# Transformer block: layer norm, masked attention, quantised convolutional feed-forward network

A Trainium2 kernel in raw Bass for eight cores, and a series of changes to it. Each change is traced through the code, then its result is given.

The kernel places all semaphores by hand: each engine runs its own instruction list, and `wait_ge` on counted increments orders one list against another. The first phase normalises 16 row tiles, transposes them, projects q, k and v, and walks 512 attention steps of `scores`, an exponential and `pv`, while the vector engine also quantises the feed-forward weights and the activations. The second phase projects the attention output, runs `mm1` for four blocks of 512 tokens by 32 feature chunks, applies a three-tap `conv` and SiLU, rounds the scaled activations in `rnd`, and accumulates them in `mm2_pair`. `step_at` tells the tensor, vector and sync lists which second matmul step goes with which `mm1` unit, and `finals` adds the result to the residual before it is stored. Small rings limit how far the engines may drift apart: three `u_sb` slots, 52 `h_act` slots, four `hq` slots and six `w2q_sb` slots.

## The inputs

The reference program's inputs, by name, type and shape, before any split over the cores:

~~~text
L0_attn_x: float32 [8, 2048, 1024]
L0_attn_wq_w: float32 [1024, 1024]
L0_attn_wq_b: float32 [1024]
L0_attn_wk_w: float32 [1024, 1024]
L0_attn_wk_b: float32 [1024]
L0_attn_wv_w: float32 [1024, 1024]
L0_attn_wv_b: float32 [1024]
L0_attn_wo_w: float32 [1024, 1024]
L0_attn_wo_b: float32 [1024]
L0_ffn_w1: float32 [4096, 1024]
L0_ffn_conv_w: float32 [4096, 1, 3]
L0_ffn_conv_b: float32 [4096]
L0_ffn_w2: float32 [1024, 4096]
~~~

## The kernel

This version passes the check below. Parts that the changes do not touch are left out, as marked.

~~~python
import numpy as np
import ml_dtypes
from contextlib import ExitStack
import concourse.bass as bass
import concourse.mybir as mybir
from concourse.bass_utils import run_bass_kernel_spmd
from concourse.alu_op_type import AluOpType as OP
F32 = mybir.dt.float32
BF16 = mybir.dt.bfloat16
FP8 = mybir.dt.float8e4
I32 = mybir.dt.int32
RSEED = float(0x5F3759DF)
AF = mybir.ActivationFunctionType
AX = mybir.AxisListType.X
T, C, H, DH, DF = 2048, 1024, 16, 64, 4096
NT = T // 128
NCH = C // 128
NJC = DF // 128
NHP = H // 2
QB = 512
NQB = T // QB
TBS = 512
NTB = T // TBS
M32 = 12582912.0
M64 = 6755399441055744.0
EPS = 1e-5
# ... lines 27 to 29 left out
NP = 5
NB1 = 4
def _build():
    nc = bass.Bass("TRN2", target_bir_lowering=False)
    def din(name, shape, dt=F32):
        return nc.dram_tensor(name, list(shape), dt, kind="ExternalInput").ap()
# ... lines 36 to 45 left out
    out_d = nc.dram_tensor("out", [T, C], F32, kind="ExternalOutput").ap()
    w1q_d = nc.dram_tensor("w1q_stage", [NJC // 2, 128, 2048], FP8, kind="Internal").ap()
    w2q_d = nc.dram_tensor("w2q_stage", [NJC // 2, 128, 2048], FP8, kind="Internal").ap()
    res_d = nc.dram_tensor("res_stage", [T, C], F32, kind="Internal").ap()
    st = ExitStack()
    E = st.enter_context
    semn, cnt = {}, {}
    def sem(name):
        if name not in semn:
            semn[name] = E(nc.semaphore(name))
            cnt[name] = 0
        return semn[name]
    def inc(name, by=1):
        sem(name); cnt[name] += by
        return cnt[name]
    def val(name):
        sem(name); return cnt[name]
    identf = E(nc.sbuf_tensor("identf_s", [128, 128], F32))
    identb = E(nc.sbuf_tensor("identb_s", [128, 128], BF16))
    ones128 = E(nc.sbuf_tensor("ones128_s", [128, 128], F32))
    bqc = E(nc.sbuf_tensor("bqc", [128, 8], F32))
    bkc = E(nc.sbuf_tensor("bkc", [128, 8], F32))
    bvc = E(nc.sbuf_tensor("bvc", [128, 8], F32))
    cws = E(nc.sbuf_tensor("cws", [128, 96], F32))
    cwe = E(nc.sbuf_tensor("cwe_s", [128, 192], F32))
    cbc = E(nc.sbuf_tensor("cbc", [128, 32], F32))
    meff = E(nc.sbuf_tensor("meff", [128, 1], F32))
    meffneg = E(nc.sbuf_tensor("meffneg", [128, 1], F32))
    keep = E(nc.sbuf_tensor("keep", [128, 16], F32))
    negm = E(nc.sbuf_tensor("negm", [128, 16], F32))
    rstd = E(nc.sbuf_tensor("rstd", [128, 16], F32))
    nmr = E(nc.sbuf_tensor("nmr", [128, 16], F32))
    mvar = E(nc.sbuf_tensor("mvar", [128, 2 * 16], F32))
    mvv = mvar.ap().rearrange("p (t k) -> p t k", k=2)
    ln_w = E(nc.sbuf_tensor("ln_w", [128, 4 * 2], F32))
    shc = E(nc.sbuf_tensor("shc", [128, 16], F32))
    bst = E(nc.sbuf_tensor("bst", [128, 2 * 12], F32))
    wsum = E(nc.sbuf_tensor("wsum", [128, 2 * 32], F32))
    sw = E(nc.sbuf_tensor("sw", [128, 2], F32))
    mw = E(nc.sbuf_tensor("mw", [128, 2], F32))
    tiny = E(nc.sbuf_tensor("tiny", [128, 16], F32))
    mx4 = E(nc.sbuf_tensor("mx4", [128, 4], F32))
    rc4 = E(nc.sbuf_tensor("rc4", [128, 4], F32))
    rden = E(nc.sbuf_tensor("rden", [128, 8], F32))
    xqT = E(nc.sbuf_tensor("xqT", [128, NCH * 2048], BF16))
    xqTv = xqT.ap().rearrange("p (c t) -> p c t", c=NCH)
    att = ExitStack()
    A = att.enter_context
    xnT = A(nc.sbuf_tensor("xnT", [128, NCH * 2048], BF16))
    xnTv = xnT.ap().rearrange("p (c t) -> p c t", c=NCH)
    wv_sb = A(nc.sbuf_tensor("wv_sb", [128, 2 * 4096], BF16))
    wqk = A(nc.sbuf_tensor("wqk", [128, 4 * 1024], BF16))
    g_xh = nc.sbuf_tensor("xhead", [128, 8 * 1024], F32); xh = g_xh.__enter__()
    g_xh.__exit__(None, None, None)
    ctx = A(nc.sbuf_tensor("ctx", [128, NCH * 2048], BF16))
    ctxv = ctx.ap().rearrange("p (c t) -> p c t", c=NCH)
    strm = A(nc.sbuf_tensor("strm", [128, 4 * 1024], F32))
    g_z8 = nc.sbuf_tensor("z8", [128, 4 * 1024], FP8); z8 = g_z8.__enter__()
    g_z8.__exit__(None, None, None)
    qbuf = A(nc.sbuf_tensor("qbuf", [128, 2 * 1024], BF16))
    kT = A(nc.sbuf_tensor("kroll", [128, 2 * 2048], BF16))
    kTv = kT.ap().rearrange("p (s t) -> p s t", s=2)
    qz = A(nc.sbuf_tensor("qz", [128, 4 * 1024], BF16))
    v_sb = A(nc.sbuf_tensor("v_sb", [128, NT * H * 65], BF16))
    v_v = v_sb.ap().rearrange("p (t h d) -> p t h d", t=NT, h=H)
    probs = A(nc.sbuf_tensor("probs", [128, NP * 1024], BF16))
    cn = A(nc.sbuf_tensor("cn", [128, 2 * 512], BF16))
    cnv = cn.ap().rearrange("p (s q d) -> p s q d", s=2, q=4)
    psV = A(nc.psum_tensor("psV", [128, 1024], F32))
    psQ = A(nc.psum_tensor("psQ", [128, 1024], F32))
    psS = A(nc.psum_tensor("psS", [128, 2048], F32))
    blk = E(nc.Block())
    def on(engname, fn):
        getattr(blk, engname)(fn)
    def w_src(ch):
        if ch < W1CH:
            r, h = ch // 4, ch % 4
            return w1_d[r * 128:(r + 1) * 128, h * 1024:(h + 1) * 1024]
        return w2_d[(ch - W1CH) * 128:(ch - W1CH + 1) * 128, :]
    NW = W1CH + W2CH
    NIT = NHP * NQB
    NSTEP = NIT * NT
    HS = NT - 5
# ... lines 129 to 190 left out
    for step in range(HS, NSTEP):
        cap = cap_full if step < 25 * NT else cap_less
        credit = min(credit + cap[step % NT], 4.0)
        while credit > 0.3:
# ... lines 195 to 204 left out
            if nxt == n_pieces[cur[0]]:
                ends.append(step)
                kinds.append(cur[0])
                cur = None
    assert cur is None and not wait_list, (cur, wait_list)
    first_z = min(i for i in range(NSTEP) for e in step_strm[i] if e[0] == "z")
    done_at = {jb: step for step in range(NSTEP) for jb, p in step_pieces[step]}
# ... lines 212 to 221 left out
    NJOB = len(jobs)
    J_QKV = max(n for n, j in enumerate(jobs) if j[0] in "kqv") + 1
    J_X = max(n for n, j in enumerate(jobs) if j[0] == "x") + 1
# ... lines 225 to 228 left out
    def slot(j):
        n = jidx[j] % 2
        return psQ[:, n * 512:(n + 1) * 512]
    loads = [e for e in strm_items if e[0] in "wxz"]
    lidx = {e: n for n, e in enumerate(loads)}
    def strm_slot(e):
        b = lidx[e] % 4
        return strm[:, b * 1024:(b + 1) * 1024]
# ... lines 237 to 268 left out
    WQST = 16 * (NW // 4)
    def a_gload(g):
# ... lines 271 to 273 left out
        gv = [0]
        def dep(instr):
            instr.then_inc(sem("gv"), 1)
            gv[0] += 1
            g.wait_ge(sem("gv"), gv[0])
        def rsqrt(p):
# ... lines 280 to 292 left out
            g.tensor_tensor(nmr[:, cols], negm[:, cols], rstd[:, cols],
                            OP.mult).then_inc(sem("ln_s"), 1)
        for p in range(NT // 2):
            rsqrt(p)
# ... lines 297 to 319 left out
    def a_scalar_consts(s):
        s.dma_start(out=identb[:], in_=idb_d[:]).then_inc(sem("cstb"), 16)
        for dst, src in [(bqc[:], bq_d[:]), (bkc[:], bk_d[:])]:
            s.dma_start(out=dst, in_=src).then_inc(sem("cstq"), 16)
    on("scalar", a_scalar_consts)
    CST = 16 * 6
    def a_scalar(s):
# ... lines 327 to 344 left out
        def exps(i):
# ... lines 346 to 349 left out
            s.activation(out=probs[:, (i % NP) * 1024:(i % NP + 1) * 1024],
                         in_=psS[:, b * 1024:(b + 1) * 1024],
                         func=AF.Exp, scale=0.125, bias=-B0).then_inc(sem("p_e"), 1)
        for i in range(NT):
            norm(i)
# ... lines 355 to 362 left out
    def a_tensor(t):
        t.wait_ge(sem("cstb"), 16)
        def tile_transpose(i):
            t.wait_ge(sem("ln_x"), i + 1)
            b = i % 2
            for half in range(2):
                if i >= 1:
                    t.wait_ge(sem("ln_e"), 2 * i + half - 1)
                for j in range(4):
                    c = 4 * half + j
                    o = 1024 + half * 512 + j * 128
                    mm = t.matmul(psS[:, o:o + 128],
                                  qbuf[:, b * 1024 + c * 128:b * 1024 + (c + 1) * 128],
                                  identb[:], start=True, stop=True)
                mm.then_inc(sem("ln_t"), 1)
        def piece(job, p):
            kind, a, b = job
            if p == 0 and jidx[job] >= 2:
                t.wait_ge(sem("pq_ev"), jidx[job] - 1)
            ps = slot(job)
            if kind == "k":
# ... lines 384 to 418 left out
            else:
                t.wait_ge(sem("ws_r"), 1)
                mm = t.matmul(ps[:, 0:2], ones128[:], tiny[:, 2:4], start=True, stop=True)
            if p == last_piece[kind]:
                mm.then_inc(sem("pq_pe"), 1)
        def scores(g):
            it, kc = divmod(g, NT)
            hp = it // NQB
            if 1 <= g < HS:
                t.wait_ge(sem("p_e"), g)
            elif g == HS:
                t.wait_ge(sem("ln_e"), 2 * NT)
            elif g > HS:
                t.wait_ge(sem("p_e"), g - 1)
            b = 0 if g < HS else g % 2
            if kc == 0:
                t.wait_ge(sem("pq_ev"), jidx[("q", it, 0)] + 1)
            if it % NQB == 0 and kc % 4 == 0:
                t.wait_ge(sem("pq_ev"), jidx[("k", hp, kc // 4)] + 1)
            for hh in range(2):
                mm = t.matmul(psS[:, b * 1024 + hh * 512:b * 1024 + (hh + 1) * 512],
                              kTv[:, hp % 2, kc * 128:(kc + 1) * 128],
                              qz[:, (it % 4) * 1024 + hh * 512:(it % 4) * 1024 + (hh + 1) * 512],
                              start=True, stop=True)
            mm.then_inc(sem("p_s"), 1)
        def pv(g):
            it, kc = divmod(g, NT)
            hp = it // NQB
            t.wait_ge(sem("p_e"), g + 1)
            if it % NQB == 0:
                t.wait_ge(sem("pq_ev"), jidx[("v", kc, hp // 2)] + 1)
            for hh in range(2):
                if kc == 0 and it >= 1:
                    t.wait_ge(sem("cn_w"), 2 * (it - 1) + hh + 1)
                for qt in range(4):
                    o = (g % NP) * 1024 + hh * 512 + qt * 128
                    mm = t.matmul(psV[:, hh * 512 + qt * 65:hh * 512 + (qt + 1) * 65],
                                  probs[:, o:o + 128], v_v[:, kc, 2 * hp + hh, :],
                                  start=(kc == 0 and qt == 0), stop=(kc == NT - 1),
                                  skip_group_check=True)
            mm.then_inc(sem("p_pv"), 1)
        for i in range(NT + 1):
            if i < NT:
                tile_transpose(i)
            if i >= 7:
                pv(i - 7)
            for job in head_after[i]:
                for p in range(8):
                    piece(job, p)
            if i >= 5:
                scores(i - 5)
        for i in range(HS, NSTEP):
            if i + 1 < NSTEP:
                scores(i + 1)
            for job, p in step_pieces[i]:
                piece(job, p)
            for g in pv_at[i]:
# ... lines 476 to 479 left out
    def a_vector(v):
        v.memset(tiny[:, 4:5], 1.0).then_inc(sem("p0v"), 1)
        v.wait_ge(sem("p0v"), 1)
        v.tensor_scalar(tiny[:, 0:1], tiny[:, 4:5], 2.0 ** -30, 1.0,
                        OP.add, OP.subtract).then_inc(sem("p0v"), 1)
        v.wait_ge(sem("p0v"), 2)
        v.tensor_scalar(tiny[:, 1:2], tiny[:, 0:1], 2.0 ** 30, None,
                        OP.mult).then_inc(sem("p0v"), 1)
        v.wait_ge(sem("p0v"), 3)
        v.tensor_scalar(meff[:], tiny[:, 1:2], M64, M32,
                        OP.mult, OP.add).then_inc(sem("p0v"), 1)
        v.wait_ge(sem("p0v"), 4)
        v.tensor_scalar(meffneg[:], meff[:], -1.0, None, OP.mult).then_inc(sem("p0v"), 1)
        v.wait_ge(sem("p0v"), 5)
        dv = [0]
        def dep(instr):
            instr.then_inc(sem("dv"), 1)
            dv[0] += 1
        def stats(i):
            b = i % 8
            c = lambda j, k: bst[:, (i % 2) * 12 + j:(i % 2) * 12 + k]
            xt = xh[:, b * 1024:(b + 1) * 1024]
            v.wait_ge(sem(f"x_l{b}"), 16 * (i // 8 + 1))
            v.bn_stats(c(0, 6), xt[:, 0:512])
            dep(v.bn_stats(c(6, 12), xt[:, 512:1024]))
            v.wait_ge(sem("dv"), dv[0])
            dep(v.bn_aggr(mvar[:, 2 * i:2 * i + 2], c(0, 12)))
            v.wait_ge(sem("dv"), dv[0])
            v.tensor_scalar(keep[:, i:i + 1], xt[:, 0:1], mvar[:, 2 * i:2 * i + 1], 0.0,
                            OP.subtract, OP.not_equal).then_inc(sem("ln_v"), 1)
        def evac(job):
            kind, a, b = job
            ps = slot(job)
            v.wait_ge(sem("pq_pe"), jidx[job] + 1)
            if kind == "k":
                if a >= 2:
                    v.wait_ge(sem("p_s"), 64 * (a - 1))
                v.tensor_scalar(kTv[:, a % 2, b * 512:(b + 1) * 512], ps, bkc[:, a:a + 1], None,
                                OP.add).then_inc(sem("pq_ev"), 1)
            elif kind == "q":
                hp, o = a // NQB, (a % 4) * 1024
                if a == 0:
                    v.wait_ge(sem("qz0"), 1)
                if a >= 4:
                    v.wait_ge(sem("p_s"), NT * (a - 3))
                v.tensor_scalar(qz[0:64, o:o + 512], ps[0:64, :], bqc[0:64, hp:hp + 1], None,
                                OP.add)
                v.tensor_scalar(qz[64:128, o + 512:o + 1024], ps[64:128, :],
                                bqc[64:128, hp:hp + 1], None, OP.add).then_inc(sem("pq_ev"), 1)
            elif kind == "v":
                v.tensor_scalar(v_v[:, a, 4 * b:4 * b + 4, 0:64],
                                ps[:, 0:256].rearrange("p (h d) -> p h d", h=4),
                                keep[:, a:a + 1], None, OP.mult)
                v.tensor_copy(v_v[:, a, 4 * b:4 * b + 4, 64:65],
                              keep[:, a:a + 1].unsqueeze(1).to_broadcast([128, 4, 1])
                              ).then_inc(sem("pq_ev"), 1)
            elif kind == "t":
                hp, qb = a // NQB, a % NQB
                v.tensor_scalar(ctxv[:, hp, qb * 512:(qb + 1) * 512], ps, bvc[:, hp:hp + 1], None,
                                OP.add).then_inc(sem("pq_ev"), 1)
            elif kind == "x":
                v.tensor_copy(xqTv[:, 4 * b:4 * b + 4, a * 128:(a + 1) * 128],
                              ps.rearrange("p (c t) -> p c t", c=4)).then_inc(sem("pq_ev"), 1)
            else:
                v.tensor_scalar(mw[:], ps[:, 0:2], 1.0 / (C * DF), 1e-5,
                                OP.mult, OP.max).then_inc(sem("pq_ev"), 1)
                v.wait_ge(sem("pq_ev"), jidx[job] + 1)
                v.reciprocal(sw[:], mw[:])
                v.tensor_scalar(cws[:], cws[:], mw[:, 0:1], None, OP.mult)
                v.tensor_scalar(cwe[:], cwe[:], mw[:, 0:1], None,
                                OP.mult).then_inc(sem("wmv"), 1)
        def norm(it):
            s2 = it % 2
            v.wait_ge(sem("p_pv"), NT * (it + 1))
            if it >= 2:
                v.wait_ge(sem("pq_pe"), jidx[("t", it - 2, 0)] + 1)
            for hh in range(2):
                acc_v = psV[:, hh * 512:hh * 512 + 260].rearrange("p (q d) -> p q d", q=4)
                dep(v.reciprocal(rden[:, 4 * hh:4 * hh + 4], acc_v[:, :, 64:65].rearrange(
                    "p q d -> p (q d)")))
            for hh in range(2):
                acc_v = psV[:, hh * 512:hh * 512 + 260].rearrange("p (q d) -> p q d", q=4)
                v.wait_ge(sem("dv"), dv[0] - 1 + hh)
                v.tensor_tensor(cnv[:, s2, :, hh * 64:(hh + 1) * 64], acc_v[:, :, 0:64],
                                rden[:, 4 * hh:4 * hh + 4].unsqueeze(2).to_broadcast([128, 4, 64]),
                                OP.mult).then_inc(sem("cn_w"), 1)
        def strm_wait(e):
            n = lidx[e]
            v.wait_ge(sem(f"sm_l{n % 4}"), 16 * (n // 4 + 1))
        def strm_task(kind, n, part):
# ... lines 570 to 573 left out
            elif kind == "x":
                xt = strm_slot((kind, n))
                if part == 0:
                    strm_wait((kind, n))
                    v.tensor_scalar(xt, xt, negm[:, n:n + 1], rstd[:, n:n + 1],
                                    OP.add, OP.mult).then_inc(sem("xq_a"), 1)
                elif part == 1:
                    v.wait_ge(sem("xq_a"), 2 * n + 1)
                    dep(v.reduce_max(tiny[:, 5:6], xt, axis=AX, apply_absolute_value=True))
                elif part == 2:
                    v.wait_ge(sem("dv"), dv[0])
                    dep(v.tensor_scalar(tiny[:, 6:7], tiny[:, 5:6], 1e-5, None, OP.max))
                    v.wait_ge(sem("dv"), dv[0])
                    v.tensor_scalar(tiny[:, 7:8], tiny[:, 6:7], 1.0 / 127.0, None, OP.mult)
                    dep(v.reciprocal(tiny[:, 8:9], tiny[:, 6:7]))
                    v.wait_ge(sem("dv"), dv[0])
                    dep(v.tensor_scalar(tiny[:, 9:10], tiny[:, 8:9], 127.0, None, OP.mult))
                else:
                    v.wait_ge(sem("dv"), dv[0])
                    v.tensor_scalar(xt, xt, tiny[:, 9:10], meff[:, 0:1],
                                    OP.mult, OP.add).then_inc(sem("xq_a"), 1)
                    v.wait_ge(sem("xq_a"), 2 * n + 2)
                    if n < 2:
                        v.wait_ge(sem("ln_t"), 2 * NT)
                    else:
                        v.wait_ge(sem("pq_pe"), jidx[("x", n - 2, 1)] + 1)
                    xqv = v.tensor_scalar(qbuf[:, (n % 2) * 1024:(n % 2 + 1) * 1024], xt,
# ... lines 601 to 603 left out
            elif kind == "m":
                v.wait_ge(sem("sm_done"), lidx[("w", NW - 1)] + 1)
                v.reduce_sum(tiny[:, 2:3], wsum[:, 0:W1CH], axis=AX)
                v.reduce_sum(tiny[:, 3:4], wsum[:, W1CH:NW], axis=AX).then_inc(sem("ws_r"), 1)
            else:
                wt = strm_slot((kind, n))
                if part == 0:
                    strm_wait((kind, n))
                    v.wait_ge(sem("wmv"), 1)
                    sc = sw[:, 0:1] if n < W1CH else sw[:, 1:2]
                    v.tensor_scalar(wt, wt, sc, 1.0, OP.mult, OP.min).then_inc(sem("wz"), 1)
                elif part == 1:
                    v.wait_ge(sem("wz"), 2 * n + 1)
                    v.tensor_scalar(wt, wt, -1.0, meff[:, 0:1],
                                    OP.max, OP.add).then_inc(sem("wz"), 1)
                else:
                    v.wait_ge(sem("wz"), 2 * n + 2)
                    if n < 4:
                        v.wait_ge(sem("pq_pe"), J_X)
                    else:
                        v.wait_ge(sem(f"wqst{n % 4}"), 16 * (n // 4))
                    v.tensor_scalar(z8[:, (n % 4) * 1024:(n % 4 + 1) * 1024], wt,
                                    meffneg[:, 0:1], None, OP.add, saturate=False).then_inc(
                                        sem("wqv"), 1)
                    v.engine_nop().then_inc(sem("sm_done"), 1)
        for i in range(NT + 4):
            if i < NT:
                stats(i)
            if i == 4:
                v.wait_ge(sem("cstq"), 16 * 2)
            if 3 <= i:
                for job in head_after[i - 3]:
                    evac(job)
        v.wait_ge(sem("cst"), CST)
        for i in range(HS, NSTEP):
            it, s = divmod(i, NT)
            if s == 1 and it >= 1:
                norm(it - 1)
            for kind, n, part in step_strm[i]:
                strm_task(kind, n, part)
            for job in step_jobs[i]:
                evac(job)
        norm(NIT - 1)
# ... lines 647 to 649 left out
    psA = E(nc.psum_tensor("psA", [128, 2048], F32))
    psC = E(nc.psum_tensor("psC", [128, 1536], F32))
    psX = E(nc.psum_tensor("psX", [128, 512], F32))
    NHR = 52
    NHQ = 4
    NB2 = 6
    LAG = 6
    LAG_END = 10
    NPAIR = (NTB - 1) * NJC
    NM2 = NPAIR + NJC
    R_END = NPAIR - LAG_END
    step_at, nr = {}, 0
    for g in range(NJC + LAG, NTB * NJC):
        if g // NJC < NTB - 1 or g % NJC not in (23, 25, 27, 29):
            step_at[g] = nr
            nr += 1
    assert nr == R_END
    step_at[NTB * NJC] = R_END
    NPT = 12
    m1_after = [range(2 + (5 * ti + 1) // 2, 2 + (5 * ti + 6) // 2) for ti in range(NPT)]
    assert m1_after[NPT - 1].stop == NJC
    g_wo = nc.sbuf_tensor("wo_bf", [128, 8 * 1024], BF16); wo_bf = g_wo.__enter__()
    g_wo.__exit__(None, None, None)
    hq = E(nc.sbuf_tensor("hq", [128, NHQ * 512], BF16))
    w2q_sb = E(nc.sbuf_tensor("w2q_sb", [128, NB2 * 2048], FP8))
    xarea = E(nc.sbuf_tensor("xarea", [128, 4 * 1024], F32))
    xb = xarea[:, 0:3 * 1024]
    bob = xarea[:, 3 * 1024:4 * 1024]
    xo = xarea
    w1q_sb = E(nc.sbuf_tensor("w1q_sb", [128, NB1 * 2048], FP8))
    ab = E(nc.sbuf_tensor("ab", [128, 4 * 512], F32))
    u_sb = E(nc.sbuf_tensor("u_sb", [128, 3 * 512], F32))
    shb_sb = E(nc.sbuf_tensor("shb_sb", [128, 512], F32))
    h_act = E(nc.sbuf_tensor("h_act", [128, NHR * 512], F32))
    amw = E(nc.sbuf_tensor("amw", [128, 2 * 512], F32))
    dg = amw[:, 512:1024]
    edge = E(nc.sbuf_tensor("edge", [128, NJC * 6], F32))
    def mbank(g):
        return psC[:, (g % 3) * 512:(g % 3) * 512 + 512]
    def gbank(k, j):
        if k == 2 * NTB - 1:
            return psX[:, 0:512] if j == 3 else psC[:, j * 512:(j + 1) * 512]
        return psA[:, j * 512:(j + 1) * 512]
    def h_slot(g):
        return (g + 16) % NHR
# ... lines 695 to 702 left out
    def shb_unit(r):
        if r >= NPAIR:
            return shb_sb[:]
        half = (r % 32) // 16
        return shb_sb[:, half * 256:(half + 1) * 256].unsqueeze(1).to_broadcast([128, 2, 256])
    def hq_unit(r):
        o = (r % NHQ) * 512
        if r >= NPAIR:
            return hq[:, o:o + 512]
        return hq[:, o:o + 512].rearrange("p (j t) -> p j t", j=2)
    def w2_load_of(r):
        return r if r < NPAIR else NPAIR + (r - NPAIR) // 2
    def w2_step_after(n):
        return n + 1 if n < NPAIR else NPAIR + 2 * (n - NPAIR) + 2
# ... lines 717 to 724 left out
    PJWO = val("pj_wo")
    def p5_gpsimd(g):
# ... lines 727 to 733 left out
        for r in range(NM2):
            g.wait_ge(sem("f_chs"), min(r // NJC, NTB - 1) + 1)
            if r >= 2:
                g.wait_ge(sem("f_q"), r - 1)
            g.tensor_tensor(h_unit(r), h_unit(r), shb_unit(r), OP.mult).then_inc(sem("f_qa"), 1)
    on("gpsimd", p5_gpsimd)
    def p5_scalar(s):
# ... lines 741 to 762 left out
        def silu_one(tb, jc):
            g = tb * NJC + jc
            s.wait_ge(sem("f_cv"), g + 1)
            if g >= NHR:
                tp, jp = divmod(g - NHR, NJC)
                s.wait_ge(sem("f_q"), 32 * tp + 16 + jp // 2 + 1)
            o = h_slot(g) * 512
            s.activation(out=h_act[:, o:o + 512], in_=u_sb[:, (g % 3) * 512:(g % 3 + 1) * 512],
# ... lines 771 to 785 left out
        NG = NTB * NJC
# ... lines 787 to 798 left out
    def p5_tensor(t):
        def proj(ti):
            for co in range(2):
                n = ti * 2 + co
                if n >= 4:
                    t.wait_ge(sem("pj_ev"), n - 3)
                for cc in range(NCH):
                    mm = t.matmul(psA[:, (n % 4) * 512:(n % 4) * 512 + 512],
                                  ctxv[:, cc, ti * 128:(ti + 1) * 128],
                                  wo_bf[:, cc * 1024 + co * 512:cc * 1024 + (co + 1) * 512],
                                  start=(cc == 0), stop=(cc == NCH - 1))
                mm.then_inc(sem("pj_o"), 1)
        def mm1(tb, jc):
            g = tb * NJC + jc
            n, b = g // 2, (g // 2) % NB1
            t.wait_ge(sem(f"f_w1l{b}"), 16 * (n // NB1 + 1))
            o = b * 2048 + (g % 2) * 128
            if g >= 3:
                t.wait_ge(sem("f_cv"), g - 2)
            for cc in range(NCH):
                mm = t.matmul(mbank(g),
                              w1q_sb[:, o + cc * 256:o + cc * 256 + 128],
                              xqTv[:, cc, tb * 512:tb * 512 + 512],
                              start=(cc == 0), stop=(cc == NCH - 1))
            if tb == 0:
                if jc >= 1:
                    t.wait_ge(sem("f_e"), jc)
                for cc in range(NCH):
                    halo = xqT[:, cc * 2048 + 511:cc * 2048 + 511 + 1536].rearrange(
                        "p (b w) -> p b w", b=3)[:, :, 0:2]
                    mm = t.matmul(psX[:, jc * 6:jc * 6 + 6],
                                  w1q_sb[:, o + cc * 256:o + cc * 256 + 128],
                                  halo, start=(cc == 0), stop=(cc == NCH - 1))
            mm.then_inc(sem("f_m1"), 1)
        def mm2_one(k, r, j, jc, col):
            o = (r % NHQ) * 512 + col
            w = (w2_load_of(r) % NB2) * 2048 + (jc % 2) * 1024 + (j % 2) * 512
            return t.matmul(gbank(k, j), hq[:, o:o + 128], w2q_sb[:, w:w + 512],
                            start=(jc == 0), stop=(jc == NJC - 1))
        def w2_wait(r):
            n = w2_load_of(r)
            t.wait_ge(sem(f"f_w2l{n % NB2}"), 16 * (n // NB2 + 1))
        def mm2_pair(r):
            k, p = r // 16, r % 16
            t.wait_ge(sem("f_q"), r + 1)
            w2_wait(r)
            if p in (0, 15):
                for j in range(4):
                    if p == 0 and k >= 1:
                        t.wait_ge(sem("f_fin"), 4 * (k - 1) + j + 1)
                    for m in range(2):
                        mm = mm2_one(k, r, j, 2 * p + m, m * 256 + (j // 2) * 128)
                    if p == 15 and j < 3:
                        mm.then_inc(sem("f_bk"), 1)
            else:
                for m in range(2):
                    for j in range(4):
                        mm = mm2_one(k, r, j, 2 * p + m, m * 256 + (j // 2) * 128)
            mm.then_inc(sem("f_m2"), 1)
        def chain_max(tb):
            t.wait_ge(sem("f_cha"), tb + 1)
            if tb >= 1:
                t.wait_ge(sem("f_chs"), tb)
            for j in range(4):
                mm = t.transpose(psX[:, j * 128:(j + 1) * 128],
                                 amw[:, j * 128:(j + 1) * 128], identf[:])
            mm.then_inc(sem("f_cht"), 1)
        def chain_rows(tb):
            t.wait_ge(sem("f_chd"), 4 * (tb + 1))
            for j in range(4):
                mm = t.matmul(psX[:, j * 128:(j + 1) * 128], ones128[:],
                              dg[:, j * 128:(j + 1) * 128], start=True, stop=True)
            mm.then_inc(sem("f_chb"), 1)
        t.wait_ge(sem("p_e"), NSTEP)
        mm1(0, 0)
        j_t = ("t", NIT - 1, 0)
# ... lines 875 to 877 left out
            mm = t.matmul(slot(j_t)[:, j * 128:(j + 1) * 128], cnv[:, (NIT - 1) % 2, j, :],
                          identb[:], start=True, stop=True)
        mm.then_inc(sem("pq_pe"), 1)
        mm1(0, 1)
        t.wait_ge(sem("pq_ev"), NJOB)
        t.wait_ge(sem("pj_wo"), PJWO)
        for ti in range(NPT):
            proj(ti)
            for jc in m1_after[ti]:
                mm1(0, jc)
        for tb in range(1, NTB):
            for jc in range(NJC):
                if tb == 1 and NPT + jc < NT:
                    proj(NPT + jc)
                mm1(tb, jc)
                r = step_at.get(tb * NJC + jc)
                if r == 0:
                    t.wait_ge(sem("pj_ev"), 2 * NT)
                if r is not None:
                    mm2_pair(r)
                if jc == 3:
                    chain_max(tb - 1)
                if jc == 4:
                    chain_rows(tb - 1)
        for r in range(R_END, NPAIR):
            mm2_pair(r)
            if r == R_END + 4:
                chain_max(NTB - 1)
            if r == R_END + 6:
                chain_rows(NTB - 1)
        t.wait_ge(sem("f_chs"), NTB)
        t.wait_ge(sem("f_cv"), NTB * NJC)
        k6, k7 = 2 * NTB - 2, 2 * NTB - 1
        for jc in range(2):
            r = NPAIR + jc
            t.wait_ge(sem("f_q"), r + 1)
            w2_wait(r)
            for j in range(4):
                mm2_one(k7, r, j, jc, 256 + (j // 2) * 128)
        for jc in range(2):
            r = NPAIR + jc
            for j in range(4):
                if jc == 0:
                    t.wait_ge(sem("f_fin"), 4 * (k6 - 1) + j + 1)
                mm = mm2_one(k6, r, j, jc, (j // 2) * 128)
            mm.then_inc(sem("f_m2"), 1)
        for jc in range(2, NJC - 4):
            r = NPAIR + jc
            t.wait_ge(sem("f_q"), r + 1)
            w2_wait(r)
            for j in range(4):
                mm2_one(k6, r, j, jc, (j // 2) * 128)
            for j in range(4):
                mm = mm2_one(k7, r, j, jc, 256 + (j // 2) * 128)
            mm.then_inc(sem("f_m2"), 1)
        for jc in range(NJC - 4, NJC):
            t.wait_ge(sem("f_q"), NPAIR + jc + 1)
            w2_wait(NPAIR + jc)
        for k, col in ((k6, 0), (k7, 256)):
            for j in range(4):
                for jc in range(NJC - 4, NJC):
# ... lines 939 to 941 left out
    def p5_vector(v):
        v.wait_ge(sem("wmv"), 1)
        def evac(ti):
            b = ti % 3
            for co in range(2):
                n = ti * 2 + co
                v.wait_ge(sem("pj_o"), n + 1)
                v.wait_ge(sem("pj_xb"), ti + 1)
                dst = xb[:, b * 1024 + co * 512:b * 1024 + (co + 1) * 512]
                v.tensor_tensor(dst, psA[:, (n % 4) * 512:(n % 4) * 512 + 512], dst,
                                OP.add).then_inc(sem("pj_ev"), 1)
        def conv(tb, jc):
            g = tb * NJC + jc
            ub = g % 3
            ps = mbank(g)
            ua = u_sb[:, ub * 512:(ub + 1) * 512]
            if tb == 0:
                v.wait_ge(sem("f_m1"), g + 1)
                v.tensor_tensor(edge[:, jc * 6:jc * 6 + 6], psX[:, jc * 6:jc * 6 + 6],
                                cwe[:, jc * 6:jc * 6 + 6], OP.mult).then_inc(sem("f_e"), 1)
            v.wait_ge(sem("f_c1"), g + 1)
            v.scalar_tensor_tensor(ua[:, 1:512], ps[:, 0:511], cws[:, jc * 3:jc * 3 + 1],
                                   ua[:, 1:512], OP.mult, OP.add).then_inc(sem("f_o2"), 1)
            v.wait_ge(sem("f_o2"), g + 1)
            tap3 = v.scalar_tensor_tensor(ua[:, 0:511], ps[:, 1:512],
                                          cws[:, jc * 3 + 2:jc * 3 + 3],
                                          ua[:, 0:511], OP.mult, OP.add)
            if tb >= 1:
                tap3.then_inc(sem("f_cv"), 1)
            else:
                tap3.then_inc(sem("f_o3"), 1)
                v.wait_ge(sem("f_o3"), g + 1)
                v.wait_ge(sem("f_e"), jc + 1)
                v.tensor_tensor(ua[:, 511:512], ua[:, 511:512],
                                edge[:, jc * 6 + 1:jc * 6 + 2], OP.add).then_inc(sem("f_cv"), 1)
        def amax(tb, p):
            n = tb * 16 + p
            v.wait_ge(sem("f_ab"), 2 * n + 2)
            pair = ab[:, (n % 2) * 1024:(n % 2 + 1) * 1024]
            if p == 0:
                if tb >= 1:
                    v.wait_ge(sem("f_chb"), tb)
                v.tensor_copy(amw[:], pair).then_inc(sem("f_am"), 1)
            else:
                v.wait_ge(sem("f_am"), n)
                v.tensor_tensor(amw[:], amw[:], pair, OP.max).then_inc(sem("f_am"), 1)
        def amax_fold(tb):
            v.wait_ge(sem("f_am"), 16 * tb + 16)
            v.tensor_tensor(amw[:, 0:512], amw[:, 0:512], amw[:, 512:1024],
                            OP.max).then_inc(sem("f_cha"), 1)
        def chain(tb):
            v.wait_ge(sem("f_cht"), tb + 1)
            v.reduce_max(mx4[:], psX[:, 0:512].rearrange("p (j t) -> p j t", j=4),
                         axis=AX).then_inc(sem("f_v"), 1)
            v.wait_ge(sem("f_v"), 4 * tb + 1)
            v.tensor_scalar(mx4[:], mx4[:], 1e-5, None, OP.max).then_inc(sem("f_v"), 1)
            v.wait_ge(sem("f_v"), 4 * tb + 2)
            v.reciprocal(rc4[:], mx4[:]).then_inc(sem("f_v"), 1)
            v.tensor_scalar(shc[:, tb * 4:tb * 4 + 4], mx4[:], 1.0 / 127.0, mw[:, 1:2],
                            OP.mult, OP.mult).then_inc(sem("f_v"), 1)
            v.wait_ge(sem("f_v"), 4 * tb + 4)
            for j in range(4):
                v.tensor_scalar(dg[:, j * 128:(j + 1) * 128], identf[:], rc4[:, j:j + 1],
                                127.0, OP.mult, OP.mult).then_inc(sem("f_chd"), 1)
        def rnd(r):
            v.wait_ge(sem("f_qa"), r + 1)
            if r >= NHQ:
                v.wait_ge(sem("f_m2"), r - NHQ + 1)
            v.tensor_scalar(hq_unit(r), h_unit(r), meff[:, 0:1], meffneg[:, 0:1],
                            OP.add, OP.add).then_inc(sem("f_q"), 1)
        def finals(k):
            tb, half = k // 2, k % 2
            for j in range(4):
                if k >= 2 * NTB - 2:
                    v.wait_ge(sem("f_bk"), 3 * (2 * NTB - 2) + 4 * (k % 2) + j + 1)
                elif j < 3:
                    v.wait_ge(sem("f_bk"), 3 * k + j + 1)
                else:
                    v.wait_ge(sem("f_m2"), 16 * (k + 1))
                b = (k % 2) * 2 + j // 2
                if j % 2 == 0:
                    v.wait_ge(sem(f"f_xl{b}"), 16 * (k // 2 + 1))
                ti = tb * 4 + half * 2 + j // 2
                osl = xo[:, b * 1024 + (j % 2) * 512:b * 1024 + (j % 2) * 512 + 512]
                v.scalar_tensor_tensor(osl, gbank(k, j), shc[:, ti:ti + 1], osl,
                                       OP.mult, OP.add).then_inc(sem("f_fin"), 1)
        for ti in range(NPT + 1):
            for jc in (m1_after[ti - 1] if ti >= 1 else range(2)):
                conv(0, jc)
                if jc >= 5 and jc % 2 == 1:
                    amax(0, (jc - 5) // 2)
            if ti < NPT:
                evac(ti)
        for tb in range(1, NTB):
            for jc in range(NJC):
                r = step_at.get(tb * NJC + jc)
                if r is not None and r % 16 == 15:
                    finals(r // 16)
                r = step_at.get(tb * NJC + jc + 1)
                if r is not None:
                    rnd(r)
                if tb == 1 and NPT + jc < NT:
                    evac(NPT + jc)
                conv(tb, jc)
                if jc == 0:
                    amax(tb - 1, 14)
                if jc == 2:
                    amax(tb - 1, 15)
                    amax_fold(tb - 1)
                if jc == 3:
                    chain(tb - 1)
                if jc >= 5 and jc % 2 == 1:
                    amax(tb, (jc - 5) // 2)
        for r in range(R_END + 1, NPAIR):
            rnd(r)
            if r == R_END + 1:
                amax(NTB - 1, 14)
            if r == R_END + 4:
                amax(NTB - 1, 15)
                amax_fold(NTB - 1)
            if r == R_END + 6:
                chain(NTB - 1)
        rnd(NPAIR)
        rnd(NPAIR + 1)
        finals(2 * NTB - 3)
        for jc in range(2, NJC):
            rnd(NPAIR + jc)
        finals(2 * NTB - 2)
        finals(2 * NTB - 1)
    on("vector", p5_vector)
    def p5_sync(q):
        def x_load(ti):
            b = ti % 3
            if ti >= 3:
                q.wait_ge(sem(f"pj_st{b}"), 16 * (ti // 3))
            q.dma_start(out=xb[:, b * 1024:(b + 1) * 1024],
                        in_=x_d[ti * 128:(ti + 1) * 128, :]).then_inc(sem(f"pj_xl{b}"), 16)
        def res_store(ti):
            b = ti % 3
            q.wait_ge(sem("pj_ev"), 2 * ti + 2)
            q.dma_start(out=res_d[ti * 128:(ti + 1) * 128, :],
                        in_=xb[:, b * 1024:(b + 1) * 1024]).then_inc(sem(f"pj_st{b}"), 16)
            inc(f"pj_st{b}", 16)
        def w1_load(n):
            b = n % NB1
            if n >= NB1:
                q.wait_ge(sem("f_m1"), 2 * (n - NB1) + 2)
            q.dma_start(out=w1q_sb[:, b * 2048:(b + 1) * 2048],
                        in_=w1q_d[n % (NJC // 2)]).then_inc(sem(f"f_w1l{b}"), 16)
        def w2_load(n):
            if n >= NB2:
                q.wait_ge(sem("f_m2"), w2_step_after(n - NB2))
            q.dma_start(out=w2q_sb[:, (n % NB2) * 2048:(n % NB2 + 1) * 2048],
                        in_=w2q_d[n % 16]).then_inc(sem(f"f_w2l{n % NB2}"), 16)
        def xr_load(k):
            for m in range(2):
                b = (k % 2) * 2 + m
                if k >= 2:
                    q.wait_ge(sem(f"f_st{b}"), 16 * (k // 2))
                ti = 2 * k + m
                q.dma_start(out=xo[:, b * 1024:(b + 1) * 1024],
                            in_=res_d[ti * 128:(ti + 1) * 128, :]).then_inc(sem(f"f_xl{b}"), 16)
        def out_store(k):
            for m in range(2):
                b = (k % 2) * 2 + m
                ti = 2 * k + m
                q.wait_ge(sem("f_fin"), 4 * k + 2 * m + 2)
                q.dma_start(out=out_d[ti * 128:(ti + 1) * 128, :],
                            in_=xo[:, b * 1024:(b + 1) * 1024]).then_inc(sem(f"f_st{b}"), 16)
                inc(f"f_st{b}", 16)
# ... lines 1112 to 1114 left out
            x_load(ti)
        q.wait_ge(sem("wqv"), NW)
        for b in range(4):
            q.wait_ge(sem(f"wqst{b}"), WQST)
        for n in range(NB1):
            w1_load(n)
        n = NB1
        for ti in range(NT):
            res_store(ti)
            units = m1_after[ti].start if ti < NPT else NJC
            while 2 * (n - NB1) + 2 <= units:
                w1_load(n)
                n += 1
            if ti >= 1 and ti + 2 < NT:
                x_load(ti + 2)
        q.wait_ge(sem("pj_o"), 2 * NT)
        NW1 = NTB * NJC // 2
        for i in range(NJC, NTB * NJC):
            n = i // 2 + NB1
            if i % 2 == 1 and n < NW1:
                w1_load(n)
            if NJC <= i < NJC + NB2:
                w2_load(i - NJC)
            if i == NJC + 4:
                for b in range(3):
                    q.wait_ge(sem(f"pj_st{b}"), val(f"pj_st{b}"))
                xr_load(0)
                xr_load(1)
            r = step_at.get(i)
            if r is not None:
                w2_load(r + NB2)
                k = r // 16
                if k >= 1 and r % 16 == 3:
                    out_store(k - 1)
                if k >= 1 and r % 16 == 10 and k + 1 < 2 * NTB - 2:
                    xr_load(k + 1)
        for n in range(R_END + NB2, NW2):
            w2_load(n)
            if n == NPAIR + NB2 + 1:
                out_store(2 * NTB - 3)
                xr_load(2 * NTB - 2)
            if n == NPAIR + NB2 + 6:
                xr_load(2 * NTB - 1)
        out_store(2 * NTB - 2)
# ... lines 1159 to 1164 left out
_NC_CACHE = [None]
def kernel(L0_attn_x, L0_attn_wq_w, L0_attn_wq_b, L0_attn_wk_w, L0_attn_wk_b,
# ... lines 1167 to 1170 left out
    def colswizzle(w, nb, bw):
        wt = np.asarray(w, dtype=np.float32).T
        return np.ascontiguousarray(
            wt.reshape(8, 128, nb, bw).transpose(2, 1, 0, 3).reshape(nb, 128, 8 * bw))
# ... lines 1175 to 1186 left out
    cwe = f32(np.tile(cw.reshape(128, 32, 3)[:, :, (0, 2)], (1, 1, 3)).reshape(128, 192))
# ... lines 1188 to 1202 left out
~~~

## The check

Each version is built for the chip and then run in the instruction-level simulator with its race detector on. The run must end, and the outputs must be finite and agree with the reference within bounds. A version can fail by a data race (a PSUM bank conflict among them), a semaphore race, a deadlock, NaN or inf, wrong values, a read of memory that it has not written, or a refusal by the build. The simulator fills memory that was never written with NaN and refuses most reads of bytes that still belong to an earlier tile.

## Change 1, to the kernel above

~~~diff
--- before.py
+++ after.py
@@ -660,7 +660,7 @@
     R_END = NPAIR - LAG_END
     step_at, nr = {}, 0
     for g in range(NJC + LAG, NTB * NJC):
-        if g // NJC < NTB - 1 or g % NJC not in (23, 25, 27, 29):
+        if g // NJC < NTB - 1 or g % NJC not in (8, 14, 20, 26):
             step_at[g] = nr
             nr += 1
     assert nr == R_END
@@ -1034,9 +1034,10 @@
                 evac(ti)
         for tb in range(1, NTB):
             for jc in range(NJC):
-                r = step_at.get(tb * NJC + jc)
-                if r is not None and r % 16 == 15:
-                    finals(r // 16)
+                if jc == 21:
+                    finals(2 * tb - 2)
+                if jc == 5 and tb >= 2:
+                    finals(2 * tb - 3)
                 r = step_at.get(tb * NJC + jc + 1)
                 if r is not None:
                     rnd(r)
~~~

The change moves the four steps of the last block without an `mm2_pair` to 8, 14, 20 and 26, and calls `finals` at fixed `jc` 21 and 5 rather than from `step_at`. Two things are to be checked: whether each `finals` call follows every `rnd` feeding the pairs it waits for, and whether `silu_one` gets its `f_q` count before later `conv` calls need its `u_sb` slot.

In the last block, `tb` 3, `step_at` begins at 58. With `jc` 8, 14 and 20 passed over, `jc` 21 carries step 76 and step 79 lies at `jc` 24. The vector loop calls `rnd` one `jc` ahead, so `rnd(76)` stands at `jc` 20 and `rnd(79)` at `jc` 23. The added `if jc == 21:` puts `finals(4)` ahead of `rnd(77)`.

`finals(4)` opens with `v.wait_ge(sem("f_bk"), 3 * k + j + 1)`, a wait for 13. Groups 0 to 3 give three increments each, 12 in all; the next comes from `mm2_pair(79)`. TensorE stops earlier, at `mm2_pair(77)`: `t.wait_ge(sem("f_q"), r + 1)` asks 78, and `rnd(0)` to `rnd(76)` gave 77. `rnd(77)` is queued behind `finals(4)`, so the circle is closed.

At the second place, `silu_one` for `g` 116 needs `f_q` 81, given by `rnd(80)` at `jc` 24. `conv` 119 at `jc` 23 needs the `u_sb` slot this `silu_one` reads, 116 % 3 = 119 % 3 = 2. That is a second circle, but `jc` 21 is met first.

Verdict: it deadlocks.

Result: the version deadlocked.

~~~text
DeadlockException: Deadlock detected!
simulate(): machine quiescent with 5 timeline(s) still parked — deadlock:
  Core 0: DVE waits for PE, PE waits for DVE.
  Core 0: DVE is stuck at I-18687 (EventSemaphore, just before kernel.py:1026): f_bk (Sem182) is 12 and must be >= 13. PE I-16906 (Matmult, kernel.py:836) would add 1, but comes 43 instructions after I-16863, where PE is stuck; 13 more instructions would add to it.
  Core 0: PE is stuck at I-16863 (EventSemaphore, just before kernel.py:836): f_q (Sem157) is 77 and must be >= 78. DVE I-18699 (TensorScalarPtr, kernel.py:1010) would add 1, but comes 12 instructions after I-18687, where DVE is stuck; 50 more instructions would add to it.
[cut]
~~~

## Change 2, to the kernel above

~~~diff
--- before.py
+++ after.py
@@ -428,6 +428,7 @@
                 t.wait_ge(sem("p_e"), g)
             elif g == HS:
                 t.wait_ge(sem("ln_e"), 2 * NT)
+                t.wait_ge(sem("p_e"), HS)
             elif g > HS:
                 t.wait_ge(sem("p_e"), g - 1)
             b = 0 if g < HS else g % 2
@@ -460,8 +461,8 @@
         for i in range(NT + 1):
             if i < NT:
                 tile_transpose(i)
-            if i >= 7:
-                pv(i - 7)
+            if i >= 8:
+                pv(i - 8)
             for job in head_after[i]:
                 for p in range(8):
                     piece(job, p)
~~~

The change issues `pv` one iteration later in the tensor queue's head loop, as `pv(i - 8)` from `i` 8, and adds a `p_e` wait of `HS` before `scores(HS)`. Two things are to be checked: whether the head loop and `pv_at` together issue every `pv` index exactly once, and whether `p_e` can reach `HS` from tensor work queued before `scores(HS)`.

The head loop runs `i` from 0 to 16. `pv(i - 7)` issued `pv(0)` to `pv(9)`; `pv(i - 8)` from 8 issues `pv(0)` to `pv(8)`. `pv_at` is untouched, and it cannot hold `pv(9)`: in the version it starts from, a second `pv(9)` would add the same product into `psV` twice. So `pv(9)` is issued nowhere.

For the second place, `scores(10)` is issued at `i` 15 and `scores(HS)` at `i` 16. Exponential 10 writes `probs` slot 10 % 5 = 0, last read by `pv(5)`, issued at `i` 13. All that feeds the eleven `p_e` increments is queued ahead of the new wait, so this place holds and the loop goes on.

`norm(0)` then waits at `v.wait_ge(sem("p_pv"), NT * (it + 1))` for 16. `pv(16)` has `kc` 0 and starts the next accumulation, so only indices below 16 may precede it, and without 9 they give 15. `pv(16)` waits for `cn_w` 1, which only `norm(0)` raises. Each waits for the other.

Verdict: it deadlocks.

Result: the version deadlocked.

~~~text
DeadlockException: Deadlock detected!
simulate(): machine quiescent with 5 timeline(s) still parked — deadlock:
  Core 0: DVE waits for PE, PE waits for DVE.
  Core 0: DVE is stuck at I-10865 (EventSemaphore, just before kernel.py:559): p_pv (Sem139) is 15 and must be >= 16. PE I-3091 (Matmult, kernel.py:456) would add 1, but comes 9 instructions after I-3082, where PE is stuck; 495 more instructions would add to it.
  Core 0: PE is stuck at I-3082 (EventSemaphore, just before kernel.py:456): cn_w (Sem141) is 0 and must be >= 1. DVE I-10869 (TensorTensor, kernel.py:564) would add 1, but comes 4 instructions after I-10865, where DVE is stuck; 63 more instructions would add to it.
[cut]
~~~

## Change 3, to the kernel above

~~~diff
--- before.py
+++ after.py
@@ -654,20 +654,8 @@
     NHQ = 4
     NB2 = 6
     LAG = 6
-    LAG_END = 10
     NPAIR = (NTB - 1) * NJC
     NM2 = NPAIR + NJC
-    R_END = NPAIR - LAG_END
-    step_at, nr = {}, 0
-    for g in range(NJC + LAG, NTB * NJC):
-        if g // NJC < NTB - 1 or g % NJC not in (23, 25, 27, 29):
-            step_at[g] = nr
-            nr += 1
-    assert nr == R_END
-    step_at[NTB * NJC] = R_END
-    NPT = 12
-    m1_after = [range(2 + (5 * ti + 1) // 2, 2 + (5 * ti + 6) // 2) for ti in range(NPT)]
-    assert m1_after[NPT - 1].stop == NJC
     g_wo = nc.sbuf_tensor("wo_bf", [128, 8 * 1024], BF16); wo_bf = g_wo.__enter__()
     g_wo.__exit__(None, None, None)
     hq = E(nc.sbuf_tensor("hq", [128, NHQ * 512], BF16))
@@ -881,51 +869,39 @@
         mm1(0, 1)
         t.wait_ge(sem("pq_ev"), NJOB)
         t.wait_ge(sem("pj_wo"), PJWO)
-        for ti in range(NPT):
+        for ti in range(NT):
             proj(ti)
-            for jc in m1_after[ti]:
-                mm1(0, jc)
+            for jc in (2 * ti + 2, 2 * ti + 3):
+                if jc < NJC:
+                    mm1(0, jc)
         for tb in range(1, NTB):
             for jc in range(NJC):
-                if tb == 1 and NPT + jc < NT:
-                    proj(NPT + jc)
                 mm1(tb, jc)
-                r = step_at.get(tb * NJC + jc)
+                r = (tb - 1) * NJC + jc - LAG
                 if r == 0:
                     t.wait_ge(sem("pj_ev"), 2 * NT)
-                if r is not None:
+                if r >= 0:
                     mm2_pair(r)
                 if jc == 3:
                     chain_max(tb - 1)
                 if jc == 4:
                     chain_rows(tb - 1)
-        for r in range(R_END, NPAIR):
+        for r in range(NPAIR - LAG, NPAIR):
             mm2_pair(r)
-            if r == R_END + 4:
+            if r == NPAIR - 3:
                 chain_max(NTB - 1)
-            if r == R_END + 6:
+            if r == NPAIR - 1:
                 chain_rows(NTB - 1)
         t.wait_ge(sem("f_chs"), NTB)
         t.wait_ge(sem("f_cv"), NTB * NJC)
         k6, k7 = 2 * NTB - 2, 2 * NTB - 1
-        for jc in range(2):
+        for jc in range(NJC - 4):
             r = NPAIR + jc
             t.wait_ge(sem("f_q"), r + 1)
             w2_wait(r)
             for j in range(4):
-                mm2_one(k7, r, j, jc, 256 + (j // 2) * 128)
-        for jc in range(2):
-            r = NPAIR + jc
-            for j in range(4):
                 if jc == 0:
                     t.wait_ge(sem("f_fin"), 4 * (k6 - 1) + j + 1)
-                mm = mm2_one(k6, r, j, jc, (j // 2) * 128)
-            mm.then_inc(sem("f_m2"), 1)
-        for jc in range(2, NJC - 4):
-            r = NPAIR + jc
-            t.wait_ge(sem("f_q"), r + 1)
-            w2_wait(r)
-            for j in range(4):
                 mm2_one(k6, r, j, jc, (j // 2) * 128)
             for j in range(4):
                 mm = mm2_one(k7, r, j, jc, 256 + (j // 2) * 128)
@@ -1025,23 +1001,21 @@
                 osl = xo[:, b * 1024 + (j % 2) * 512:b * 1024 + (j % 2) * 512 + 512]
                 v.scalar_tensor_tensor(osl, gbank(k, j), shc[:, ti:ti + 1], osl,
                                        OP.mult, OP.add).then_inc(sem("f_fin"), 1)
-        for ti in range(NPT + 1):
-            for jc in (m1_after[ti - 1] if ti >= 1 else range(2)):
+        for ti in range(NT):
+            for jc in (2 * ti, 2 * ti + 1):
                 conv(0, jc)
                 if jc >= 5 and jc % 2 == 1:
                     amax(0, (jc - 5) // 2)
-            if ti < NPT:
-                evac(ti)
+            evac(ti)
         for tb in range(1, NTB):
             for jc in range(NJC):
-                r = step_at.get(tb * NJC + jc)
-                if r is not None and r % 16 == 15:
-                    finals(r // 16)
-                r = step_at.get(tb * NJC + jc + 1)
-                if r is not None:
+                if jc == 21:
+                    finals(2 * tb - 2)
+                if jc == 5 and tb >= 2:
+                    finals(2 * tb - 3)
+                r = (tb - 1) * NJC + jc - LAG + 1
+                if r >= 0:
                     rnd(r)
-                if tb == 1 and NPT + jc < NT:
-                    evac(NPT + jc)
                 conv(tb, jc)
                 if jc == 0:
                     amax(tb - 1, 14)
@@ -1052,19 +1026,17 @@
                     chain(tb - 1)
                 if jc >= 5 and jc % 2 == 1:
                     amax(tb, (jc - 5) // 2)
-        for r in range(R_END + 1, NPAIR):
+        for r in range(NPAIR - LAG + 1, NPAIR):
             rnd(r)
-            if r == R_END + 1:
+            if r == NPAIR - LAG + 1:
                 amax(NTB - 1, 14)
-            if r == R_END + 4:
+            if r == NPAIR - LAG + 2:
                 amax(NTB - 1, 15)
                 amax_fold(NTB - 1)
-            if r == R_END + 6:
+            if r == NPAIR - 3:
                 chain(NTB - 1)
-        rnd(NPAIR)
-        rnd(NPAIR + 1)
         finals(2 * NTB - 3)
-        for jc in range(2, NJC):
+        for jc in range(NJC):
             rnd(NPAIR + jc)
         finals(2 * NTB - 2)
         finals(2 * NTB - 1)
@@ -1118,13 +1090,9 @@
             q.wait_ge(sem(f"wqst{b}"), WQST)
         for n in range(NB1):
             w1_load(n)
-        n = NB1
         for ti in range(NT):
             res_store(ti)
-            units = m1_after[ti].start if ti < NPT else NJC
-            while 2 * (n - NB1) + 2 <= units:
-                w1_load(n)
-                n += 1
+            w1_load(ti + NB1)
             if ti >= 1 and ti + 2 < NT:
                 x_load(ti + 2)
         q.wait_ge(sem("pj_o"), 2 * NT)
@@ -1140,15 +1108,15 @@
                     q.wait_ge(sem(f"pj_st{b}"), val(f"pj_st{b}"))
                 xr_load(0)
                 xr_load(1)
-            r = step_at.get(i)
-            if r is not None:
+            r = i - NJC - LAG
+            if r >= 0:
                 w2_load(r + NB2)
                 k = r // 16
                 if k >= 1 and r % 16 == 3:
                     out_store(k - 1)
                 if k >= 1 and r % 16 == 10 and k + 1 < 2 * NTB - 2:
                     xr_load(k + 1)
-        for n in range(R_END + NB2, NW2):
+        for n in range(NPAIR - LAG + NB2, NW2):
             w2_load(n)
             if n == NPAIR + NB2 + 1:
                 out_store(2 * NTB - 3)
~~~

The change replaces `step_at` and `m1_after` with a constant lag of `LAG`, runs all projections in the first block, fixes the `finals` positions, and reorders the tail. Two things are to be checked: whether each `finals` call follows every `rnd` its awaited pairs need, and whether the tail's `amax`, `chain` and `rnd` calls interleave with `chain_max`, `chain_rows` and `mm2_pair` without a circular wait.

TensorE runs step `(tb - 1) * NJC + jc - LAG`, and `rnd` runs one `jc` ahead of it. At `jc` 21 the step is 32(tb − 1) + 15, the last pair of group `2 * tb - 2`; its `rnd` stood at `jc` 20, before `finals(2 * tb - 2)`. At `jc` 5 the step is 32(tb − 1) − 1, the last pair of group `2 * tb - 3`; its `rnd` stood at `jc` 4. `mm1` in front of each pair asks for its weight load and the `conv` three units back, so TensorE reaches it. In the last block `rnd(80)` stands at `jc` 21, so `silu_one` for `g` 116 has its `f_q` 81 before `conv` 119 needs the slot. In the first block `proj(ti)` stands behind `mm1` units up to 2ti + 1 and `evac(ti)` behind the same `conv` units, so neither list asks for work queued behind its own wait. The first place holds.

The block loop ends with `rnd(90)`. `rnd(92)` is followed by `amax_fold`, which gives `chain_max` its `f_cha` 4. `rnd(93)` gives `mm2_pair(93)` its `f_q` 94; `chain_max` follows that pair and releases `chain`. `rnd(94)` and `rnd(95)` ask `f_m2` for 91 and 92, from pairs 90 and 91. `chain_rows`, after pair 95, needs `f_chd` 16 from `chain`. `finals(5)` needs `f_m2` 96 from pair 95 and precedes `rnd(96)`, which TensorE awaits after its `f_chs` and `f_cv` waits. Every wait traced here is met by work queued ahead of it.

Verdict: it passes the check.

Result: the version passed the check.
